# First version of a fused graph-attention and ternary feed-forward kernel in raw Bass, with per-engine loops and hand-placed semaphores

A Trainium2 kernel in raw Bass, reviewed for correctness before it was run.

## The reference

~~~python
import numpy as np
import jax
import jax.numpy as jnp
def _softmax(x, axis=-1):
    return jax.nn.softmax(x, axis=axis)
def _gelu(x):
    return jax.nn.gelu(x, approximate=True)
def _silu(x):
    return jax.nn.silu(x)
def _sigmoid(x):
    return jax.nn.sigmoid(x)
def _layernorm(x, axis=-1, eps=1e-05):
    m = jnp.mean(x, axis=axis, keepdims=True)
    v = jnp.var(x, axis=axis, keepdims=True)
    return (x - m) / jnp.sqrt(v + eps)
def _scatter_add(tgt, idx, src, axis=0):
    return tgt.at[idx].add(src)
def _segment_sum(src, seg, n):
    return jax.ops.segment_sum(src, seg, n)
kernel_name = 'mk_gnn_ffn_d1_gnn_r32_be9f9b'
def setup_inputs(seed: int=0):
    np.random.seed(seed)
    _w = jnp.asarray
    def _rec_inputs():
        import jax
        import jax.numpy as jnp
        _gk = jax.random.key(seed)
        x = -0.0005963 + 1.001 * jax.random.normal(jax.random.fold_in(_gk, 1), (96, 1024), jnp.float32)
        src = jax.random.randint(jax.random.fold_in(_gk, 2), (3072,), 0, 96, jnp.int32)
        dst = jax.random.randint(jax.random.fold_in(_gk, 3), (3072,), 0, 96, jnp.int32)
        _o = jnp.argsort(dst, stable=True)
        src = src[_o]
        dst = dst[_o]
        edge_type_5 = jax.random.randint(jax.random.fold_in(_gk, 12), (3072,), 0, 5, jnp.int32)
        return (x, src, dst, edge_type_5)
    x, src, dst, edge_type_5 = _rec_inputs()
    def _L0_gnn_setup():
        import jax, jax.numpy as jnp
        import numpy as np
        N = 96
        E = 3072
        IN_F = 1024
        OUT_F = 1024
        H = 16
        D = OUT_F // H
        NUM_ETYPES = 4
        def _build_mask(edge_index, edge_type, edge_type_weights, dtype):
            src, dst = (edge_index[0], edge_index[1])
            w = jax.nn.softplus(edge_type_weights)
            mask = jnp.full((N, N), -jnp.inf, dtype=dtype)
            mask = mask.at[src, dst].set(w[edge_type - 1])
            diag = jnp.diagonal(mask)
            idx = jnp.arange(N)
            mask = mask.at[idx, idx].set(jnp.where(jnp.isneginf(diag), w[3], diag))
            return mask
        key = jax.random.key(seed)
        ks = jax.random.split(key, 20)
        p = lambda k, shape: jax.random.normal(k, shape, dtype=jnp.float32) * 0.02
        return {'x': jax.random.normal(ks[0], (N, IN_F), dtype=jnp.float32), 'edge_index': jax.random.randint(ks[1], (2, E), 0, N), 'edge_type': jax.random.randint(ks[2], (E,), 1, NUM_ETYPES + 1), 'edge_type_weights': jnp.ones((NUM_ETYPES,), jnp.float32) + 0.1 * jax.random.normal(ks[3], (NUM_ETYPES,), dtype=jnp.float32), 'wq': p(ks[4], (OUT_F, IN_F)), 'bq': p(ks[5], (OUT_F,)), 'wk': p(ks[6], (OUT_F, IN_F)), 'bk': p(ks[7], (OUT_F,)), 'wv': p(ks[8], (OUT_F, IN_F)), 'bv': p(ks[9], (OUT_F,)), 'wiq': p(ks[10], (OUT_F, OUT_F)), 'biq': p(ks[11], (OUT_F,)), 'wik': p(ks[12], (OUT_F, OUT_F)), 'bik': p(ks[13], (OUT_F,)), 'wiv': p(ks[14], (OUT_F, OUT_F)), 'biv': p(ks[15], (OUT_F,)), 'wo': p(ks[16], (OUT_F, OUT_F)), 'bo': p(ks[17], (OUT_F,))}
    _L0_gnn_all = _L0_gnn_setup()
    _L0_gnn_in = {k: v for k, v in _L0_gnn_all.items() if k in ('edge_type_weights', 'wq', 'bq', 'wk', 'bk', 'wv', 'bv', 'wiq', 'biq', 'wik', 'bik', 'wiv', 'biv', 'wo', 'bo')}
    del _L0_gnn_all
    def _L0_ffn_setup():
        import jax, jax.numpy as jnp
        import numpy as np
        B, S, D_IN, D_OUT = (16, 128, 1024, 1024)
        ACT_BITS = 8
        QB = float(2 ** (ACT_BITS - 1) - 1)
        key = jax.random.key(seed)
        k1, k2, k3 = jax.random.split(key, 3)
        x = jax.random.normal(k1, (B, S, D_IN), dtype=jnp.float32)
        ternary_weight = jax.random.randint(k2, (D_OUT, D_IN), 0, 3, dtype=jnp.int32)
        bias = jax.random.normal(k3, (D_OUT,), dtype=jnp.float32)
        act_scale = (jnp.max(jnp.abs(x)) / QB).astype(jnp.float32)
        return {'x': x, 'ternary_weight': ternary_weight, 'bias': bias, 'act_scale': act_scale}
    _L0_ffn_all = _L0_ffn_setup()
    _L0_ffn_in = {k: v for k, v in _L0_ffn_all.items() if k in ('ternary_weight', 'bias', 'act_scale')}
    del _L0_ffn_all
    return {'x': x, 'src': src, 'dst': dst, 'edge_type_5': edge_type_5, 'L0_gnn_edge_type_weights': _L0_gnn_in['edge_type_weights'], 'L0_gnn_wq': _L0_gnn_in['wq'], 'L0_gnn_bq': _L0_gnn_in['bq'], 'L0_gnn_wk': _L0_gnn_in['wk'], 'L0_gnn_bk': _L0_gnn_in['bk'], 'L0_gnn_wv': _L0_gnn_in['wv'], 'L0_gnn_bv': _L0_gnn_in['bv'], 'L0_gnn_wiq': _L0_gnn_in['wiq'], 'L0_gnn_biq': _L0_gnn_in['biq'], 'L0_gnn_wik': _L0_gnn_in['wik'], 'L0_gnn_bik': _L0_gnn_in['bik'], 'L0_gnn_wiv': _L0_gnn_in['wiv'], 'L0_gnn_biv': _L0_gnn_in['biv'], 'L0_gnn_wo': _L0_gnn_in['wo'], 'L0_gnn_bo': _L0_gnn_in['bo'], 'L0_ffn_ternary_weight': _L0_ffn_in['ternary_weight'], 'L0_ffn_bias': _L0_ffn_in['bias'], 'L0_ffn_act_scale': _L0_ffn_in['act_scale']}
def reference(x, src, dst, edge_type_5, L0_gnn_edge_type_weights, L0_gnn_wq, L0_gnn_bq, L0_gnn_wk, L0_gnn_bk, L0_gnn_wv, L0_gnn_bv, L0_gnn_wiq, L0_gnn_biq, L0_gnn_wik, L0_gnn_bik, L0_gnn_wiv, L0_gnn_biv, L0_gnn_wo, L0_gnn_bo, L0_ffn_ternary_weight, L0_ffn_bias, L0_ffn_act_scale):
    import jax
    import jax.numpy as jnp
    def _L0_gnn_ref(x, edge_index, edge_type, edge_type_weights, wq, bq, wk, bk, wv, bv, wiq, biq, wik, bik, wiv, biv, wo, bo):
        import jax, jax.numpy as jnp
        import numpy as np
        N = 96
        E = 3072
        IN_F = 1024
        OUT_F = 1024
        H = 16
        D = OUT_F // H
        NUM_ETYPES = 4
        def _build_mask(edge_index, edge_type, edge_type_weights, dtype):
            src, dst = (edge_index[0], edge_index[1])
            w = jax.nn.softplus(edge_type_weights)
            mask = jnp.full((N, N), -jnp.inf, dtype=dtype)
            mask = mask.at[src, dst].set(w[edge_type - 1])
            diag = jnp.diagonal(mask)
            idx = jnp.arange(N)
            mask = mask.at[idx, idx].set(jnp.where(jnp.isneginf(diag), w[3], diag))
            return mask
        q = x @ wq.T + bq
        k = x @ wk.T + bk
        v = x @ wv.T + bv
        q2 = (q @ wiq.T + biq).reshape(N, H, D).transpose(1, 0, 2)
        k2 = (k @ wik.T + bik).reshape(N, H, D).transpose(1, 0, 2)
        v2 = (v @ wiv.T + biv).reshape(N, H, D).transpose(1, 0, 2)
        mask = _build_mask(edge_index, edge_type, edge_type_weights, x.dtype)
        scale = 1.0 / np.sqrt(D).astype(np.float32)
        scores = jnp.einsum('hnd,hmd->hnm', q2, k2) * scale + mask[None]
        attn = jax.nn.softmax(scores, axis=-1)
        out = jnp.einsum('hnm,hmd->hnd', attn, v2)
        out = out.transpose(1, 0, 2).reshape(N, OUT_F)
        return out @ wo.T + bo
    def _L0_ffn_ref(x, ternary_weight, bias, act_scale):
        import jax, jax.numpy as jnp
        import numpy as np
        B, S, D_IN, D_OUT = (16, 128, 1024, 1024)
        ACT_BITS = 8
        QB = float(2 ** (ACT_BITS - 1) - 1)
        scale = jnp.maximum(act_scale, 1e-05)
        x_int = jnp.clip(jnp.round(x / scale), -QB, QB)
        x_dq = jnp.nan_to_num(x_int * scale, nan=0.0, posinf=10000.0, neginf=-10000.0)
        w = ternary_weight.astype(jnp.float32) - 1.0
        return jnp.einsum('bsi,oi->bso', x_dq, w) + bias
    edge_index = jnp.stack([src, dst])
    x = x + _L0_gnn_ref(_layernorm(x, axis=-1), edge_index, edge_type_5, L0_gnn_edge_type_weights, L0_gnn_wq, L0_gnn_bq, L0_gnn_wk, L0_gnn_bk, L0_gnn_wv, L0_gnn_bv, L0_gnn_wiq, L0_gnn_biq, L0_gnn_wik, L0_gnn_bik, L0_gnn_wiv, L0_gnn_biv, L0_gnn_wo, L0_gnn_bo)
    x = x + _L0_ffn_ref(_layernorm(x, axis=-1)[None], L0_ffn_ternary_weight, L0_ffn_bias, L0_ffn_act_scale)[0]
    return x
_drawn_inputs = setup_inputs
def setup_inputs(seed=0):
    import zlib
    import numpy as np
    out = dict(_drawn_inputs(seed))
    spreads = {}
    factors = {'L0_gnn_edge_type_weights': 15.208,
     'L0_gnn_wq': 4.145,
     'L0_gnn_bq': 8.0,
     'L0_gnn_wk': 4.135,
     'L0_gnn_bk': 64.0,
     'L0_gnn_bv': 4.247,
     'L0_gnn_wiq': 4.161,
     'L0_gnn_biq': 8.0,
     'L0_gnn_wik': 4.166,
     'L0_gnn_bik': 64.0,
     'L0_gnn_biv': 3.364}
    for name, (base, spread) in spreads.items():
        noise = np.random.default_rng([zlib.crc32(name.encode()), seed]).standard_normal(out[name].shape)
        drawn = base * np.exp(spread * noise) if base else spread * noise
        out[name] = jnp.asarray(drawn.astype(out[name].dtype))
    for name, factor in factors.items():
        out[name] = (out[name] * factor).astype(out[name].dtype)
    return out
~~~

## The kernel

A first version; none has passed the check yet.

The kernel computes one layer-normed graph-attention block and one layer-normed ternary-weight feed-forward block for 96 nodes, with features on the partitions. Projection weights stream through four SBUF slots while register loops on all five engines run the q, k and v projections. In the same loops, one-hot matmuls rank the edges so that the last edge written for a (src, dst) pair decides its mask type. All ordering comes from explicit counting semaphores, and each shared PSUM bank is handed between engines by done/free pairs.

~~~python
from contextlib import ExitStack
import concourse.bass as bass
from concourse import mybir
ALU = mybir.AluOpType
ACT = mybir.ActivationFunctionType
AX = mybir.AxisListType
F32 = mybir.dt.float32
BF16 = mybir.dt.bfloat16
I32 = mybir.dt.int32
U32 = mybir.dt.uint32
P = 128
N = 96
F = 1024
T = F // P
H = 16
D = F // H
E = 3072
EG = 64
NG = E // EG
HG = 4
LN_EPS = 1e-5
SCALE = 1.0 / 8.0
QB = 127.0
ROUND = 1.5 * 2.0 ** 23
NO_EDGE = -3.0e38
BIAS = 0
ETW = 8 * T
ACTS = ETW + 4
SMALL = ACTS + 1
IDENT = 0
IOTA = IDENT + P
RANK = IOTA + N
DIAG = RANK + 1
CONST = DIAG + N
def gnn_ffn(nc, x_t, small, const, edges, w_proj, w_ternary, out):
    ctx = ExitStack()
    with ctx:
        def sb(name, shape, dt=F32):
            return ctx.enter_context(nc.sbuf_tensor(name, shape, dt))
        def bank(name):
            return ctx.enter_context(nc.psum_tensor(name, [P, 512], F32))
        def sem(name):
            return ctx.enter_context(nc.semaphore(name))
        slot_a = sb("slot_a", [P, T, F])
        slot_b = sb("slot_b", [P, T, F])
        slot_c = sb("slot_c", [P, T, F])
        slot_d = sb("slot_d", [P, T, F])
        small_sb = sb("small_sb", [P, SMALL])
        const_sb = sb("const_sb", [P, CONST])
        edges_sb = sb("edges_sb", [EG, 3 * NG], I32)
        ones = sb("ones", [P, P])
        eps = sb("eps", [P, 1])
        x = sb("x", [P, T, N])
        xc = sb("xc", [P, T, N])
        sq = sb("sq", [P, T, N])
        tsum = sb("tsum", [P, N])
        ssum = sb("ssum", [P, N])
        std = sb("std", [P, N])
        rstd = sb("rstd", [P, N])
        xn = sb("xn", [P, T, N])
        qkv = sb("qkv", [P, 3 * T, N])
        q2 = sb("q2", [P, T, N])
        k2 = sb("k2", [P, T, N])
        v2t = sb("v2t", [P, T, N])
        v2 = sb("v2", [N, F])
        att = sb("att", [N, H, N])
        att_t = sb("att_t", [N, H, N])
        outt = sb("outt", [P, T, N])
        x1 = sb("x1", [P, T, N])
        x1b = sb("x1b", [P, T, N])
        xi = sb("xi", [P, T, N], BF16)
        xgood = sb("xgood", [P, T, N], BF16)
        fin = sb("fin", [P, T, N])
        smax = sb("smax", [N, H])
        ssm = sb("ssm", [N, H])
        rsm = sb("rsm", [N, H])
        edges_f = sb("edges_f", [EG, 3 * NG])
        typ3 = sb("typ3", [EG, NG])
        lvl = sb("lvl", [EG, NG])
        vote_w = sb("vote_w", [EG, NG])
        edge_tab = sb("edge_tab", [EG, NG, 3])
        edge_now = sb("edge_now", [EG, 2, 2, 3])
        src_hot = sb("src_hot", [EG, 2, 2, N], BF16)
        dst_hot = sb("dst_hot", [EG, 2, 2, N], BF16)
        blank = sb("blank", [N, 2, N])
        winner = sb("winner", [N, N])
        code = sb("code", [N, N], U32)
        sixth = sb("sixth", [N, N])
        typ = sb("typ", [N, N])
        is_typ = sb("is_typ", [N, 4, N], U32)
        mask = sb("mask", [N, N])
        wsp = sb("wsp", [N, 5, 4])
        scl = sb("scl", [P, 6])
        proj_ps = [bank("proj_ps0"), bank("proj_ps1")]
        mid = [bank(f"mid{i}") for i in range(4)]
        end = [bank("end0"), bank("end1")]
        vote_ps = mid[0:2]
        score_ps = mid
        stat_ps = end[0]
        s_x = sem("s_x")
        s_small = sem("s_small")
        s_const = sem("s_const")
        s_edges = sem("s_edges")
        landed_a = [sem(f"landed_a{j}") for j in range(T)]
        landed_b = [sem(f"landed_b{j}") for j in range(T)]
        landed_c = [sem(f"landed_c{j}") for j in range(T)]
        landed_d = [sem(f"landed_d{j}") for j in range(T)]
        proj_done = sem("proj_done")
        proj_free = sem("proj_free")
        edge_step = sem("edge_step")
        hot_ready = sem("hot_ready")
        votes_done = sem("votes_done")
        votes_free = sem("votes_free")
        pool_step = sem("pool_step")
        dve_step = sem("dve_step")
        act_step = sem("act_step")
        s_tsum = sem("s_tsum")
        s_mean = sem("s_mean")
        s_xc = sem("s_xc")
        s_sq = sem("s_sq")
        s_ssum = sem("s_ssum")
        s_var = sem("s_var")
        s_std = sem("s_std")
        s_xn = sem("s_xn")
        s_etw = sem("s_etw")
        s_scores = sem("s_scores")
        s_shift = sem("s_shift")
        s_exp = sem("s_exp")
        s_att = sem("s_att")
        s_attT = sem("s_attT")
        s_attT_sb = sem("s_attT_sb")
        s_v2 = sem("s_v2")
        s_v2_sb = sem("s_v2_sb")
        s_pv = sem("s_pv")
        s_pv_sb = sem("s_pv_sb")
        s_x1 = sem("s_x1")
        s_tern = sem("s_tern")
        s_xi = sem("s_xi")
        s_ffn = sem("s_ffn")
        s_fin = sem("s_fin")
        s_out = sem("s_out")
        ident = const_sb[:, IDENT:IDENT + P]
        iota = const_sb[0:EG, IOTA:IOTA + N]
        w_bf = slot_c[:, 0:T // 2, :].rearrange("p a b -> p (a b)").bitcast(BF16).rearrange(
            "p (o c) -> p o c", o=T)
        def head(h):
            par, u = h % 2, h // 2
            g = 2 * par + u // HG
            return par, u, g, u % HG, g * HG + u % HG
        block = ctx.enter_context(nc.Block())
        @block.sync
        def _(sp):
            for j in range(T):
                sp.dma_start(slot_a[:, j, :], w_proj[0, j]).then_inc(landed_a[j], 16)
            with sp.Fori(1, 3) as s:
                for j in range(T):
                    sp.wait_ge(proj_done, s * T + (j + 1 - T))
                    sp.dma_start(slot_a[:, j, :], w_proj[bass.ds(s, 1), j].rearrange("a p c -> p (a c)")).then_inc(landed_a[j], 16)
            for j in range(T):
                sp.dma_start(slot_b[:, j, :], w_proj[3, j]).then_inc(landed_b[j], 16)
            for j in range(T):
                sp.dma_start(slot_c[:, j, :], w_proj[4, j]).then_inc(landed_c[j], 16)
            for j in range(T):
                sp.dma_start(slot_d[:, j, :], w_proj[5, j]).then_inc(landed_d[j], 16)
            for j in range(T):
                sp.wait_ge(proj_done, 3 * T + j + 1)
                sp.dma_start(slot_b[:, j, :], w_proj[6, j]).then_inc(landed_b[j], 16)
            for j in range(T):
                sp.wait_ge(proj_done, 2 * T + j + 1)
                sp.dma_start(slot_a[:, j, :].bitcast(I32), w_ternary[j]).then_inc(landed_a[j], 16)
            for o in range(T):
                sp.wait_ge(s_fin, o + 1)
                sp.dma_start(out[:, o, :], fin[:, o, :]).then_inc(s_out, 16)
            sp.wait_ge(s_out, 16 * T)
        @block.gpsimd
        def _(pool):
            n = 0
            pool.wait_ge(s_edges, 16)
            nc.gpsimd.tensor_copy(edges_f[:], edges_sb[:]).then_inc(pool_step, 1)
            etype = edges_f[:, 2 * NG:3 * NG]
            pool.wait_ge(pool_step, 1)
            nc.gpsimd.tensor_scalar(typ3[:], etype, 4.0, None, ALU.is_equal).then_inc(pool_step, 1)
            nc.gpsimd.tensor_scalar(lvl[:], etype, 0.0, 2.5, ALU.is_equal, ALU.mult).then_inc(pool_step, 1)
            pool.wait_ge(pool_step, 3)
            nc.gpsimd.tensor_tensor(lvl[:], lvl[:], typ3[:], ALU.add).then_inc(pool_step, 1)
            pool.wait_ge(pool_step, 4)
            nc.gpsimd.tensor_scalar(typ3[:], typ3[:], -0.5, 0.5, ALU.mult, ALU.add).then_inc(pool_step, 1)
            nc.gpsimd.tensor_scalar(vote_w[:], etype, 0.5, 0.0, ALU.mult, ALU.add).then_inc(pool_step, 1)
            pool.wait_ge(pool_step, 6)
            nc.gpsimd.tensor_tensor(lvl[:], lvl[:], typ3[:], ALU.add).then_inc(pool_step, 1)
            pool.wait_ge(pool_step, 7)
            nc.gpsimd.tensor_tensor(lvl[:], lvl[:], vote_w[:], ALU.add).then_inc(pool_step, 1)
            pool.wait_ge(pool_step, 8)
            pool.wait_ge(s_const, 16)
            nc.gpsimd.tensor_scalar(vote_w[:], lvl[:], const_sb[0:EG, RANK:RANK + 1], 1.0, ALU.mult, ALU.mult).then_inc(pool_step, 1)
            pool.wait_ge(pool_step, 9)
            nc.gpsimd.tensor_copy(edge_tab[:, :, 0], edges_f[:, 0:NG]).then_inc(pool_step, 1)
            nc.gpsimd.tensor_copy(edge_tab[:, :, 1], vote_w[:]).then_inc(pool_step, 1)
            nc.gpsimd.tensor_copy(edge_tab[:, :, 2], edges_f[:, NG:2 * NG]).then_inc(pool_step, 1)
            pool.wait_ge(pool_step, 12)
            with pool.Fori(0, 3) as s:
                for j in range(T):
                    pool.wait_ge(votes_done, s * T + (j + 1))
                    nc.gpsimd.tensor_copy(edge_now[:, j % 2, :, :], edge_tab[:, bass.ds(s * (2 * T) + 2 * j, 2), :]).then_inc(edge_step, 1)
                    pool.wait_ge(edge_step, s * T + (j + 1))
                    pool.nop(nofuse=True)
                    for g in range(2):
                        nc.gpsimd.tensor_scalar(src_hot[:, j % 2, g, :], iota, edge_now[:, j % 2, g, 0:1],
                                                edge_now[:, j % 2, g, 1:2], ALU.is_equal, ALU.mult)
                        last = nc.gpsimd.tensor_scalar(dst_hot[:, j % 2, g, :], iota,
                                                       edge_now[:, j % 2, g, 2:3], 1.0,
                                                       ALU.is_equal, ALU.mult)
                    last.then_inc(hot_ready, 1)
            pool.wait_ge(s_x1, T)
            nc.gpsimd.tensor_tensor(x1b[:], x1[:], small_sb[:, BIAS + 7 * T:BIAS + 8 * T].unsqueeze(2).to_broadcast([P, T, N]),
                                    ALU.add).then_inc(pool_step, 1)
        @block.scalar
        def _(act):
            act.dma_start(x[:], x_t).then_inc(s_x, 16)
            act.dma_start(edges_sb[:], edges).then_inc(s_edges, 16)
            act.dma_start(const_sb[:], const).then_inc(s_const, 16)
            act.dma_start(small_sb[:], small).then_inc(s_small, 16)
            def layernorm(n):
                act.wait_ge(s_xc, n + 1)
                nc.scalar.activation(sq[:], xc[:], ACT.Square).then_inc(s_sq, 1)
                act.wait_ge(s_var, n + 1)
                nc.scalar.activation(std[:], stat_ps[:, N:2 * N], ACT.Sqrt, bias=eps[:, 0:1]).then_inc(s_std, 1)
            layernorm(0)
            act.sem_inc(proj_free, 2)
            act.wait_ge(s_small, 16)
            act.wait_ge(s_etw, 1)
            nc.scalar.activation(wsp[:, 1, :], wsp[:, 0, :], ACT.Exp, scale=-1.0).then_inc(act_step, 1)
            act.wait_ge(act_step, 1)
            nc.scalar.activation(wsp[:, 2, :], wsp[:, 1, :], ACT.Ln, bias=1.0).then_inc(act_step, 1)
            with act.Fori(0, 3) as s:
                for j in range(T):
                    act.wait_ge(proj_done, s * T + (j + 1))
                    nc.scalar.activation(qkv[:, bass.ds(s * T + j, 1), :].rearrange("p a n -> p (a n)"),
                                         proj_ps[j % 2][:, 0:N], ACT.Identity,
                                         bias=small_sb[:, bass.ds(s * T + (BIAS + j), 1)]).then_inc(proj_free, 1)
            def evacuate(s, dst):
                for j in range(T):
                    act.wait_ge(proj_done, s * T + j + 1)
                    nc.scalar.activation(dst[:, j, :], proj_ps[j % 2][:, 0:N], ACT.Identity,
                                         bias=small_sb[:, BIAS + s * T + j:BIAS + s * T + j + 1]).then_inc(proj_free, 1)
            evacuate(3, q2)
            evacuate(4, k2)
            for g in range(4):
                act.wait_ge(s_shift, g + 1)
                nc.scalar.activation(att[:, g * HG:(g + 1) * HG, :], att[:, g * HG:(g + 1) * HG, :],
                                     ACT.Exp).then_inc(s_exp, 1)
            evacuate(5, v2t)
            layernorm(1)
        @block.tensor
        def _(pe):
            def tile(s, j, weights, moving, k0=0):
                for k in range(T):
                    mm = nc.tensor.matmul(proj_ps[j % 2][:, 0:N], weights[:, j, k * P:(k + 1) * P],
                                          moving[:, k0 + k, :], start=(k == 0), stop=(k == T - 1))
                mm.then_inc(proj_done, 1)
            def node_sums(n):
                pe.wait_ge(s_tsum, n + 1)
                nc.tensor.matmul(stat_ps[:, 0:N], ones[:], tsum[:], start=True, stop=True).then_inc(s_mean, 1)
                pe.wait_ge(s_ssum, n + 1)
                nc.tensor.matmul(stat_ps[:, N:2 * N], ones[:], ssum[:], start=True, stop=True).then_inc(s_var, 1)
            node_sums(0)
            pe.sem_inc(votes_done, 2)
            pe.wait_ge(s_xn, 1)
            with pe.Fori(0, 3) as s:
                for j in range(T):
                    pe.wait_ge(landed_a[j], s * 16 + 16)
                    pe.wait_ge(proj_free, s * T + (j + 1))
                    tile(s, j, slot_a, xn)
                    pe.wait_ge(hot_ready, s * T + (j + 1))
                    pe.wait_ge(votes_free, s * T + (j + 1))
                    for g in range(2):
                        mm = nc.tensor.matmul(vote_ps[j % 2][0:N, g * N:(g + 1) * N], src_hot[:, j % 2, g, :],
                                              dst_hot[:, j % 2, g, :], start=True, stop=True)
                    mm.then_inc(votes_done, 1)
            def stage(s, weights, landed, times, moving, k0):
                for j in range(T):
                    pe.wait_ge(landed[j], 16 * times)
                    pe.wait_ge(proj_free, s * T + j + 1)
                    tile(s, j, weights, moving, k0)
            pe.wait_ge(proj_free, 3 * T + 2)
            stage(3, slot_b, landed_b, 1, qkv, 0)
            stage(4, slot_c, landed_c, 1, qkv, T)
            pe.wait_ge(proj_free, 5 * T + 2)
            for h in range(H):
                par, u, g, i, _ = head(h)
                if h == 0:
                    pe.wait_ge(votes_free, 3 * T + 2)
                rows = slice(D * par, D * par + D)
                mm = nc.tensor.matmul(score_ps[g][0:N, i * N:(i + 1) * N], q2[rows, u, :], k2[rows, u, :],
                                      start=True, stop=True)
            mm.then_inc(s_scores, 1)
            stage(5, slot_d, landed_d, 1, qkv, 2 * T)
            pe.wait_ge(proj_free, 6 * T + 2)
            for u in range(T):
                mm = nc.tensor.transpose(end[u // 4][0:N, (u % 4) * P:(u % 4 + 1) * P], v2t[:, u, :], ident)
                if u % 4 == 3:
                    mm.then_inc(s_v2, 1)
            for g in range(4):
                pe.wait_ge(s_att, g + 1)
                for i in range(HG):
                    mm = nc.tensor.transpose(score_ps[g][0:N, i * N:(i + 1) * N], att[:, g * HG + i, :],
                                             ident[0:N, 0:N])
                mm.then_inc(s_attT, 1)
            pe.wait_ge(s_attT_sb, 4)
            pe.wait_ge(s_v2_sb, 2)
            for h in range(H):
                par, u, g, i, a = head(h)
                mm = nc.tensor.matmul(end[u // 4][D * par:D * par + D, (u % 4) * N:(u % 4 + 1) * N],
                                      v2[:, h * D:(h + 1) * D], att_t[:, a, :], start=True, stop=True)
            mm.then_inc(s_pv, 1)
            pe.wait_ge(s_pv_sb, 2)
            stage(6, slot_b, landed_b, 2, outt, 0)
            node_sums(1)
            pe.wait_ge(s_xi, 1)
            for o in range(T):
                pe.wait_ge(s_tern, o + 1)
                if o >= 4:
                    pe.wait_ge(s_fin, o - 3)
                if o < 4:
                    bk = mid[o]
                else:
                    bk = mid[o % 4]
                for k in range(T):
                    mm = nc.tensor.matmul(bk[:, 0:N], w_bf[:, o, k * P:(k + 1) * P], xi[:, k, :],
                                          start=(k == 0), stop=(k == T - 1))
                mm.then_inc(s_ffn, 1)
        @block.vector
        def _(dve):
            steps = [0]
            def step(ins):
                steps[0] += 1
                ins.then_inc(dve_step, 1)
                dve.wait_ge(dve_step, steps[0])
            def bcast(a):
                return a.unsqueeze(1).to_broadcast([P, T, N])
            def layernorm_stats(n, src):
                nc.vector.tensor_reduce(tsum[:], src[:].rearrange("p t n -> p n t"), AX.X, ALU.add).then_inc(s_tsum, 1)
                dve.wait_ge(s_mean, n + 1)
                nc.vector.tensor_tensor(xc[:], src[:], bcast(stat_ps[:, 0:N]), ALU.subtract).then_inc(s_xc, 1)
                dve.wait_ge(s_sq, n + 1)
                nc.vector.tensor_reduce(ssum[:], sq[:].rearrange("p t n -> p n t"), AX.X, ALU.add).then_inc(s_ssum, 1)
                dve.wait_ge(s_std, n + 1)
                step(nc.vector.reciprocal(rstd[:], std[:]))
            nc.vector.memset(eps[:], LN_EPS)
            step(nc.vector.memset(ones[:], 1.0 / F))
            dve.wait_ge(s_x, 16)
            layernorm_stats(0, x)
            nc.vector.tensor_tensor(xn[:], xc[:], bcast(rstd[:]), ALU.mult).then_inc(s_xn, 1)
            dve.wait_ge(s_small, 16)
            step(nc.vector.tensor_scalar(wsp[:, 3, :], small_sb[0:N, ETW:ETW + 4], 0.0, None, ALU.max))
            nc.vector.scalar_tensor_tensor(out=wsp[:, 0, :], in0=wsp[:, 3, :], scalar=2.0,
                                           in1=small_sb[0:N, ETW:ETW + 4], op0=ALU.mult,
                                           op1=ALU.subtract).then_inc(s_etw, 1)
            step(nc.vector.tensor_scalar(scl[:, 0:1], small_sb[:, ACTS:ACTS + 1], 1e-5, None, ALU.max))
            step(nc.vector.reciprocal(scl[:, 1:2], scl[:, 0:1]))
            dve.wait_ge(s_const, 16)
            step(nc.vector.tensor_copy(winner[:], const_sb[0:N, DIAG:DIAG + N]))
            dve.sem_inc(votes_free, 2)
            base = steps[0]
            with dve.Fori(0, 3) as s:
                for j in range(T):
                    dve.wait_ge(votes_done, s * T + (j + 3))
                    nc.vector.tensor_scalar(blank[:], vote_ps[j % 2][0:N, 0:2 * N].rearrange(
                        "p (g n) -> p g n", g=2), 0.0, None, ALU.is_equal).then_inc(dve_step, 1)
                    for g in range(2):
                        at = base + 4 * j + 2 * g + 1
                        dve.wait_ge(dve_step, s * (4 * T) + at)
                        nc.vector.tensor_tensor(winner[:], winner[:], blank[:, g, :], ALU.mult).then_inc(dve_step, 1)
                        dve.wait_ge(dve_step, s * (4 * T) + (at + 1))
                        last = nc.vector.tensor_tensor(winner[:], winner[:], vote_ps[j % 2][0:N, g * N:(g + 1) * N], ALU.add)
                        if g == 0:
                            last.then_inc(dve_step, 1)
                    last.then_inc(votes_free, 1)
                    dve.wait_ge(votes_free, s * T + (j + 3))
            steps[0] += 4 * T * 3
            step(nc.vector.tensor_scalar(code[:], winner[:].bitcast(U32), 22, None, ALU.logical_shift_right))
            step(nc.vector.tensor_scalar(sixth[:], code[:], 63.5, 1.0 / 6.0, ALU.subtract, ALU.mult))
            step(nc.vector.tensor_scalar(sixth[:], sixth[:], ROUND, ROUND, ALU.add, ALU.subtract))
            step(nc.vector.scalar_tensor_tensor(out=typ[:], in0=sixth[:], scalar=-6.0, in1=code[:],
                                                op0=ALU.mult, op1=ALU.add))
            nc.vector.memset(mask[:], NO_EDGE)
            dve.wait_ge(act_step, 2)
            step(nc.vector.tensor_tensor(wsp[:, 4, :], wsp[:, 2, :], wsp[:, 3, :], ALU.add))
            for t in range(4):
                last = nc.vector.tensor_scalar(is_typ[:, t, :], typ[:], 62.0 + t, None, ALU.is_equal)
            step(last)
            for t in range(4):
                step(nc.vector.copy_predicated(mask[:], is_typ[:, t, :], wsp[:, 4, t:t + 1].to_broadcast([N, N])))
            dve.wait_ge(s_scores, 1)
            for g in range(4):
                heads = slice(g * HG, (g + 1) * HG)
                a = att[:, heads, :]
                step(nc.vector.scalar_tensor_tensor(
                    out=a, in0=score_ps[g][0:N, 0:HG * N].rearrange("p (h n) -> p h n", h=HG), scalar=SCALE,
                    in1=mask[:].unsqueeze(1).to_broadcast([N, HG, N]), op0=ALU.mult, op1=ALU.add))
                step(nc.vector.tensor_reduce(smax[:, heads], a, AX.X, ALU.max))
                nc.vector.tensor_tensor(a, a, smax[:, heads].unsqueeze(2).to_broadcast([N, HG, N]),
                                        ALU.subtract).then_inc(s_shift, 1)
            for g in range(4):
                heads = slice(g * HG, (g + 1) * HG)
                a = att[:, heads, :]
                dve.wait_ge(s_exp, g + 1)
                step(nc.vector.tensor_reduce(ssm[:, heads], a, AX.X, ALU.add))
                step(nc.vector.reciprocal(rsm[:, heads], ssm[:, heads]))
                nc.vector.tensor_tensor(a, a, rsm[:, heads].unsqueeze(2).to_broadcast([N, HG, N]),
                                        ALU.mult).then_inc(s_att, 1)
            for b in range(2):
                dve.wait_ge(s_v2, b + 1)
                nc.vector.tensor_copy(v2[:, b * 512:(b + 1) * 512], end[b][0:N, :]).then_inc(s_v2_sb, 1)
            for g in range(4):
                dve.wait_ge(s_attT, g + 1)
                nc.vector.tensor_copy(att_t[:, g * HG:(g + 1) * HG, :],
                                      score_ps[g][0:N, 0:HG * N].rearrange("p (h n) -> p h n", h=HG)).then_inc(s_attT_sb, 1)
            dve.wait_ge(s_pv, 1)
            for b in range(2):
                nc.vector.tensor_copy(outt[:, b * 4:(b + 1) * 4, :],
                                      end[b][:, 0:4 * N].rearrange("p (u n) -> p u n", u=4)).then_inc(s_pv_sb, 1)
            for j in range(T):
                dve.wait_ge(proj_done, 6 * T + j + 1)
                nc.vector.scalar_tensor_tensor(out=x1[:, j, :], in0=proj_ps[j % 2][:, 0:N],
                                               scalar=small_sb[:, BIAS + 6 * T + j:BIAS + 6 * T + j + 1],
                                               in1=x[:, j, :], op0=ALU.add, op1=ALU.add).then_inc(proj_free, 1)
                dve.wait_ge(proj_free, 6 * T + j + 3)
            dve.sem_inc(s_x1, T)
            layernorm_stats(1, x1)
            step(nc.vector.tensor_scalar(rstd[:], rstd[:], scl[:, 1:2], None, ALU.mult))
            step(nc.vector.tensor_tensor(xc[:], xc[:], bcast(rstd[:]), ALU.mult))
            nc.vector.tensor_tensor(xgood[:], xc[:], xc[:], ALU.is_equal)
            step(nc.vector.tensor_scalar(sq[:], xc[:], QB, -QB, ALU.min, ALU.max))
            step(nc.vector.tensor_scalar(xi[:], sq[:], ROUND, ROUND, ALU.add, ALU.subtract))
            nc.vector.tensor_tensor(xi[:], xi[:], xgood[:], ALU.mult).then_inc(s_xi, 1)
            for j in range(T):
                dve.wait_ge(landed_a[j], 64)
                nc.vector.tensor_scalar(w_bf[:, j, :], slot_a[:, j, :].bitcast(I32), -1.0, None, ALU.add).then_inc(s_tern, 1)
            for o in range(T):
                dve.wait_ge(s_ffn, o + 1)
                if o == 0:
                    dve.wait_ge(pool_step, 13)
                nc.vector.scalar_tensor_tensor(out=fin[:, o, :], in0=mid[o % 4][:, 0:N], scalar=scl[:, 0:1],
                                               in1=x1b[:, o, :], op0=ALU.mult, op1=ALU.add).then_inc(s_fin, 1)
def kernel(x, src, dst, edge_type_5, L0_gnn_edge_type_weights, L0_gnn_wq, L0_gnn_bq, L0_gnn_wk, L0_gnn_bk,
           L0_gnn_wv, L0_gnn_bv, L0_gnn_wiq, L0_gnn_biq, L0_gnn_wik, L0_gnn_bik, L0_gnn_wiv, L0_gnn_biv,
           L0_gnn_wo, L0_gnn_bo, L0_ffn_ternary_weight, L0_ffn_bias, L0_ffn_act_scale):
    import numpy as np
    import concourse.bacc as bacc
    from concourse.bass_utils import run_bass_kernel_spmd
    def chunks(w):
        return np.asarray(w).reshape(T, P, T, P).transpose(0, 3, 2, 1).reshape(T, P, F)
    small = np.empty((P, SMALL), np.float32)
    for i, b in enumerate((L0_gnn_bq, L0_gnn_bk, L0_gnn_bv, L0_gnn_biq, L0_gnn_bik, L0_gnn_biv, L0_gnn_bo,
                           L0_ffn_bias)):
        small[:, BIAS + i * T:BIAS + (i + 1) * T] = np.asarray(b).reshape(T, P).T
    small[:, ETW:ETW + 4] = np.asarray(L0_gnn_edge_type_weights)[None, :]
    small[:, ACTS] = np.asarray(L0_ffn_act_scale)
    const = np.zeros((P, CONST), np.float32)
    const[:, IDENT:IDENT + P] = np.eye(P)
    const[:, IOTA:IOTA + N] = np.arange(N)[None, :]
    const[:, RANK] = 2.0 ** (3.0 * (np.arange(P) % EG) - 96.0)
    const[:N, DIAG:DIAG + N] = np.eye(N) * 3.0 * 2.0 ** -96
    arrays = {
        "in_x_t": np.ascontiguousarray(np.asarray(x).reshape(N, T, P).transpose(2, 1, 0)),
        "in_small": small,
        "in_const": const,
        "in_edges": np.ascontiguousarray(np.concatenate(
            [np.asarray(a).reshape(NG, EG).T for a in (src, dst, edge_type_5)], axis=1)),
        "in_w_proj": np.stack([chunks(w) for w in (L0_gnn_wq, L0_gnn_wk, L0_gnn_wv, L0_gnn_wiq, L0_gnn_wik,
                                                   L0_gnn_wiv, L0_gnn_wo)]),
        "in_w_ternary": np.ascontiguousarray(chunks(L0_ffn_ternary_weight)),
    }
    nc = bacc.Bacc("TRN2", target_bir_lowering=False, num_devices=1)
    aps = [nc.dram_tensor(name, a.shape, mybir.dt.from_np(a.dtype), kind="ExternalInput").ap()
           for name, a in arrays.items()]
    out = nc.dram_tensor("out", (P, T, N), F32, kind="ExternalOutput").ap()
    gnn_ffn(nc, *aps, out)
    r = run_bass_kernel_spmd(nc, [arrays], core_ids=[0])
    return r.results[0]["out"].reshape(P, T, N).transpose(2, 1, 0).reshape(N, F)
~~~

## The check

The check is the build for the chip, then a run in the instruction-level simulator with its race detector on. The run must end, and the outputs must be finite and agree with the reference within bounds. The ways it can end:

A. it passes
B. a data race: two accesses to the same memory (SBUF, PSUM or DRAM) that nothing orders, a PSUM bank conflict among them
C. a semaphore race: a wait that different increments can meet, or an increment or clear that is not ordered with a wait and can change what the wait sees
D. deadlock or hang: instructions wait on each other for ever, whether the build finds the cycle, the simulator stops, or the run times out
E. NaN or inf turns up in an output or on the way
F. wrong values: finite, but they differ from the reference by more than the check allows
G. a read of memory that was never written or still holds another tile's data, or an access out of bounds
H. the build refuses the kernel: no space, an operand or instruction that the hardware rules do not allow, or a check of the builder such as low-precision accumulation
I. the chip stops the program with an error

## The review, before the run

**Projection pipeline.** `proj_done` reaches 3T from the PE loop and 4T from stages 3 to 6, 7T in all. `proj_free` starts at 2 and gains 6T from ACT, then T from DVE.
- Tile i waits for `proj_free` ≥ i+1, so evacuations 0..i-2 are finished and bank i%2 is idle.
- DVE's first increment follows `proj_done` ≥ 6T+1. That lies behind `pe.wait_ge(proj_free, 6 * T + 2)`, so ACT and DVE increments cannot mix.

**Weight slots.**
- The reload of `slot_a[:, j]` waits for `s * T + (j + 1 - T)`, which is 1 at s=1, j=0. PE had already waited for the earlier DMA, so one DMA per `landed_a[j]` is in flight.
- `landed_a` reaches 64, which DVE waits for before the ternary conversion. `landed_b` reaches 32 for stage 6.
- `w_bf` overlays `slot_c`. DVE writes it after `proj_done` 7T, long after stage 4 read the slot.

**Edge votes.** With i = 8s+j:
- Pool waits for `votes_done` ≥ i+1, meaning votes through i-2 are done. This frees `src_hot`, `dst_hot` and `edge_now` of that parity.
- PE waits for `votes_free` ≥ i+1, so DVE has left bank i%2. DVE waits for i+3, which counts the initial 2.
- DVE adds four to `dve_step` per trip, matching `base + 4 * j + 2 * g + 1` and `steps[0] += 4 * T * 3`.

**Vote arithmetic.**
- The levels are 1, 1.5, 2 and 3, with types 0 and 4 both at 3, matching `w[edge_type - 1]`.
- Weights 2^(3r-96) are exact in bf16. Lower ranks add less than 0.43 of the unit, so bit 22 and the exponent survive.
- The code is 62+6r+t, and (code-63.5)/6 lies within 0.25 of r. An empty cell gives 66 and matches no type. The diagonal seed gives 65, type 3.

**PSUM.** All eight banks are used.
- Scores start after `votes_free` 3T+2. The two 64-row halves go to different banks through `g = 2 * par + u // HG`. This avoids the row-tile collision in the Trainium skill's PSUM page.
- Attention transposes wait for `s_att`, which follows the DVE read of that score bank.
- `end[0]` passes from statistics to v2 transposes, PV, then statistics again. Each handoff passes through `s_xn`, `s_v2_sb` or `s_tsum`.
- FFN matmul o waits for `s_fin` ≥ o-3 before reusing `mid[o % 4]`.

**Deadlock.** ACT runs the exponentials before `evacuate(5, v2t)`. PE can issue two stage 5 tiles, then stops. The exponentials need only `s_scores`, issued before stage 5, so the chain moves.

**Transitive ordering.** PE reads `ident` without waiting for `s_const`, but DVE and Pool waited for it first. Pool reads `small_sb` behind `s_x1`, and DVE had waited for `s_small`. Unsignalled writes such as `eps`, `mask` and `xgood` precede a signalled DVE instruction.

**Uninitialised reads and space.** Columns read from `end[b]` and `score_ps[g]` are all written. SBUF use is about 205.6 KB per partition against roughly 213 KB usable.

**Numerics.** The mask -3e38 stays finite after adding a score and subtracting the maximum. Every row has a diagonal entry. Quantised values up to 127 are exact in bf16, and rounding is half-even. A few rounding flips cost about 0.04 each on outputs near 26.

**Least trusted.** Two register-addressed operands deserve the least trust. The first is the ACT bias `small_sb[:, bass.ds(s * T + (BIAS + j), 1)]`; Pool copies its pointer scalars to the fixed `edge_now`, while this one stays dynamic. The second is `w_proj[bass.ds(s, 1), j].rearrange("a p c -> p (a c)")`, which merges a size-one axis whose stride does not match its neighbour. The builder could refuse either. Both address the right data if accepted.

Chances: A 0.60, B 0.07, C 0.04, D 0.04, E 0.02, F 0.06, G 0.02, H 0.14, I 0.01.

Forecast: A

## The result

The version passed the check.

## Why

The pass means the build accepted the kernel, the race detector stayed quiet and the outputs matched. No other run is shown, so what each ordering line contributes is read from the code. None of the altered versions described below was run.

**Projection banks.** `act.sem_inc(proj_free, 2)` seeds two free banks, and PE tile i waits for i+1. That value means evacuations 0 to i-2 are done, so bank i%2 is idle. A wait of i would let a tile overwrite a bank still being read. ACT's six stages bring the count to 6T+2. PE waits for exactly that before the v2 transposes, so DVE's stage 6 increments cannot meet ACT's.

**Weight reload.** The wait `s * T + (j + 1 - T)` equals (s-1)T+j+1, the count after tile j of the previous trip. One smaller, and the DMA could overwrite weights still being read. PE has already waited for the earlier load of that slot. Each `landed_a[j]` therefore has one transfer in flight and ends at 64, the value DVE waits for.

**Votes.** With i = 8s+j, Pool and PE wait for i+1 and DVE for i+3, the seed of 2 included. DVE adds four to `dve_step` per pass, which matches `base + 4 * j + 2 * g + 1` and `steps[0] += 4 * T * 3`. The g=1 add signals `votes_free`, and `dve.wait_ge(votes_free, s * T + (j + 3))` holds the next pass until `winner` is written.

**Vote numbers.** Levels are 1, 1.5, 2 and 3, and ranks are a factor of 8 apart. All lower ranks together add at most 3/7 of the unit, less than the smallest gap of 0.5. Shifting by 22 therefore yields 62+6r+t. A rank spacing of 4 could add nearly a whole unit and turn t = 0 (level 1) into t = 1 (level 1.5). An empty cell decodes to 66 and matches none of 62 to 65. The diagonal seed decodes to 65, so every softmax row has an unmasked entry.

**Standalone increment.** `dve.sem_inc(s_x1, T)` is not attached to the instructions that write `x1`. It is sound because `dve.wait_ge(proj_free, 6 * T + j + 3)` follows each write, and that value is 2 + 6T + (j+1). Without the wait, Pool could read `x1` before the last write landed.

**Row tiles.** Even and odd heads use different 64-row halves of the array. `g = 2 * par + u // HG` puts them in different banks. The Trainium skill's page "PSUM — Partial Sum Buffer" says that row tiles must not access one bank at the same time.

**Deadlock.** In PE's code the scores come before `stage(5, ...)`. In ACT's code the exponentials come before `evacuate(5, v2t)`. PE may stop at the third stage 5 tile until ACT evacuates. ACT's exponentials wait only for `s_shift`, which needs scores already issued.

**Dynamic operands.** The register-addressed bias and the merged size-one axis in `w_proj[bass.ds(s, 1), j]` were accepted, and the outputs computed through them agreed with the reference within the bounds.

The evidence does not settle how much numerical margin remains. It also does not show whether `pool.nop(nofuse=True)` is needed.

## On a chip

The Trainium skill's page "ScalarE: Activation LUTs" gives the chip's `Sqrt` and `Exp` as table fits with loose error budgets. Those errors could move a value across a rounding boundary in the quantiser, and nothing shown says whether the simulator reproduces them. No chip run is shown.

## The review in hindsight

The forecast was right. What decided it was counting each semaphore with its seed: `proj_free` to i+1, `votes_done` to i+3, and `dve_step` at four per trip. The order of exponentials and `evacuate(5, v2t)` was also followed to an end rather than left as a worry.

H was put at 0.14 because of the register-addressed bias and the merged size-one axis. The review said that both address the right data if accepted, and the pass is consistent with that. The printed code alone could not show what the builder accepts.

One gap is real. The review justified the unsignalled writes but did not take up `dve.sem_inc(s_x1, T)`, a standalone increment. It used `s_x1` as Pool's ordering for `small_sb` without showing that `x1` is complete at that point. The per-tile wait on `proj_free` closes it and deserved a line.

## What to carry to other kernels

When counters are seeded to stand for free buffers, write the count as a formula of the flattened trip number and check every wait against it, including the first trip and the handover after the loop. Where a semaphore is raised by a standalone instruction, look for a wait or an explicit drain just before it that proves the data is complete, since the Trainium skill's PSUM page says an increment on a sequencer instruction can fire before earlier engine work ends. Where two engines add to one semaphore and different increments could meet a wait on it, find the wait that separates their increments.
